# A change to a kernel

A Trainium2 kernel in Tile for eight cores. Each change is traced through the code before it is run; then its result is given, and at the end why.

## The inputs

From the reference program:

~~~python
kernel_name = 'mk_xattn_ffn_d1_seqx_r2_6088c4'
~~~

The reference program's inputs, by name, type and shape, before any split over the cores:

~~~text
x: bfloat16 [2, 2048, 512]
ctx_1024: bfloat16 [2, 128, 512]
mask_Bx1xSxS2_fk0: bfloat16 [2, 1, 2048, 128]
L0_xattn_wq_w: bfloat16 [512, 512]
L0_xattn_wq_b: bfloat16 [512]
L0_xattn_wk_w: bfloat16 [512, 512]
L0_xattn_wk_b: bfloat16 [512]
L0_xattn_wv_w: bfloat16 [512, 512]
L0_xattn_wv_b: bfloat16 [512]
L0_xattn_wo_w: bfloat16 [512, 512]
L0_xattn_wo_b: bfloat16 [512]
L0_ffn_w_freq_real: bfloat16 [512, 512]
L0_ffn_w_freq_imag: bfloat16 [512, 512]
L0_ffn_bias: bfloat16 [512]
~~~

## The kernel

This version passes the check below.

~~~python
import numpy as np
import concourse.bass as bass
import concourse.tile as tile
from concourse import mybir
from concourse.kernels.custom_comms.operand import get_peer_info
from concourse.libnrt import PhysicalAddress, logical_to_physical_core_id
from concourse.masks import make_identity
BF = mybir.dt.bfloat16
F32 = mybir.dt.float32
ACT = mybir.ActivationFunctionType
ALU = mybir.AluOpType
ENG = mybir.EngineType
D = 512
H = 16
HD = 32
ROWS = 512
KEYS = 128
N_CORES = 8
TINY = 1e-36
WARM = 8
LOAD = dict(
    x0=2800, x1=2800, wq=4400, cs=4800, x2=5600, x3=5600, bqk=5650, wk=7200, ms=7950, wv=9550,
    wr=11150, ft=11750, wi=13350, bo=13750, gt=15350, wo=16950, bf=17350,
)
EPS = 1e-5
def input_shard_spec():
    rows = ("core_b", "hbm")
    return {
        "x": ("core_a", rows, None),
        "ctx_1024": ("core_a", None, None),
        "mask_Bx1xSxS2_fk0": ("core_a", None, rows, None),
    }
def _bf16(a):
    import jax.numpy as jnp
    return np.asarray(jnp.asarray(a.astype(np.float32)).astype(jnp.bfloat16))
def _tables():
    k = np.arange(D)
    ang = 2.0 * np.pi * ((k[:, None] * k[None, :]) % D) / D
    C, S = np.cos(ang), np.sin(ang)
    f = np.zeros((4, 128, 2, 2, 192))
    g = np.zeros((2, 128, 4, 512))
    for nb in range(4):
        for par in range(2):
            n = slice(nb * 128 + par, nb * 128 + 128, 2)
            t = np.concatenate([S[:256, n], C[:256, n], -S[:256, n]], axis=1)
            f[nb, :, :, par] = t.reshape(2, 128, 192).transpose(1, 0, 2)
    for jh in range(2):
        j = slice(jh * 256, jh * 256 + 256)
        t = np.concatenate([C[:, j], -S[:, j]], axis=1) / D
        g[jh] = t.reshape(4, 128, 512).transpose(1, 0, 2)
    return _bf16(f), _bf16(g)
ORDER = [
    "ct", "st0", "st1", "rs0", "xh0", "rs1", "xt0", "xh1", "st2", "xe0:ACT", "xt1", "pb", "rs2",
    "pbe:ACT", "q0", "cte:DVE", "st3", "xh2", "xe1:ACT", "q0e:ACT", "k", "mt", "ke:DVE", "rs3",
    "xt2", "xh3", "mte:ACT", "s1", "s0", "e1", "q1", "xe2:DVE", "nz1", "e0", "xt3", "nz0",
    "q1e:ACT", "fr1", "pc1:Pool", "xe3:ACT", "fi0", "v", "ve:ACT", "s3", "pc0:Pool", "q3", "fr0",
    "pa0:Pool", "pa1:Pool", "e3", "nz3", "pb1:Pool", "s2", "fi1", "q3e:ACT", "e2", "q2", "pv1",
    "nz2", "pa3:Pool", "q2e:ACT", "pc3:DVE", "s5", "pb3:Pool", "u00", "xb1", "s4", "u10", "e5",
    "rc1", "pc2:DVE", "pv3", "pb2:Pool", "nz5", "rc3", "u01", "pb0:Pool", "nt1", "s7", "pa2:Pool",
    "e4", "nt3", "ue0:ACT", "pc5:Pool", "nz4", "pv2", "pb5:Pool", "e7", "rc2", "pc4:Pool", "pv0",
    "u11", "pa5:DVE", "rc0", "nt2", "ue1:ACT", "pa4:Pool", "nz7", "nt0", "s6", "a1", "e6", "pv5",
    "pb4:Pool", "m", "rc5", "pv4", "pb7:Pool", "nz6", "rc4", "ae1:ACT", "pc7:Pool", "me:ACT", "b1",
    "nt5", "nt4", "pa7:DVE", "a2", "pv7", "xb2", "ae2:ACT", "x11", "ga", "xb0", "rc7", "a0", "b2",
    "pa6:DVE", "xf1:DVE", "pb6:DVE", "nt7", "pc6:DVE", "ag", "ae0:ACT", "b0", "x12", "pv6", "x10",
    "xf0:Pool", "rc6", "nt6", "c2", "ce2:ACT", "c0", "a3", "ce0:ACT", "ae3:DVE", "c1", "mo2", "mo0",
    "xb3", "ce1:DVE", "b3", "nm0", "d0", "nm2", "mo1", "sq0", "x13", "l20", "c3", "r20", "xf2:Pool",
    "sq2", "xf3:Pool", "l22", "y0", "nm1", "d2", "sq1", "ce3:DVE", "mo3", "l21", "d1", "r22", "nm3",
    "y2", "sq3", "r21", "d3", "y1", "z0", "l23", "z1", "o0", "z2", "r23", "y3", "z3", "o3", "o1",
    "o2",
]
class Plan:
    def __init__(self):
        self.t = {}
    def add(self, name, eng, dur, deps=(), emit=None, at=0, take=None, give=(), alt=None):
        assert name not in self.t, name
        self.t[name] = dict(
            name=name, eng=eng, dur=dur, deps=list(deps), emit=emit, at=at, take=take,
            give=list(give), alt=alt,
        )
    def order(self):
        assert {e.split(":")[0] for e in ORDER} == set(self.t)
        return ORDER
def kernel(tc, ins, outs):
    nc = tc.nc
    x = ins["x"][:, :, :][0].rearrange("(t p) d -> p t d", p=128)
    ctx = ins["ctx_1024"][:, :, :][0]
    mask = ins["mask_Bx1xSxS2_fk0"][:, :, :, :][0, 0].rearrange("(t p) k -> p t k", p=128)
    out = outs[0][:, :, :].rearrange("b s d -> (b s) d")
    ftab_np, gtab_np = _tables()
    ftab = nc.inline_tensor(ftab_np, name="ftab")
    gtab = nc.inline_tensor(gtab_np, name="gtab")
    def wview(name):
        return ins[name][:, :].rearrange("(kb p) d -> p kb d", p=128)
    with (
        tc.tile_pool(name="const", bufs=1) as cp,
        tc.tile_pool(name="work", bufs=2) as wp,
        tc.tile_pool(name="small", bufs=4) as sp,
        tc.tile_pool(name="psc", bufs=2, space=bass.MemoryType.PSUM) as psc,
        tc.tile_pool(name="pctx", bufs=2, space=bass.MemoryType.PSUM) as pctx,
        tc.tile_pool(name="pgen", bufs=2, space=bass.MemoryType.PSUM) as pgen,
        tc.manual_schedule(
            engines={ENG.PE, ENG.Activation, ENG.DVE, ENG.Pool, ENG.SP}
        ),
    ):
        xs = cp.tile([128, 4, D], BF, name="xs")
        cs = cp.tile([128, D], BF, name="cs")
        bqk = cp.tile([8, 128], BF, name="bqk")
        wk = cp.tile([128, 4, D], BF, name="wk")
        wq = cp.tile([128, 4, D], BF, name="wq")
        ms = cp.tile([128, 4, KEYS], BF, name="ms")
        wv = cp.tile([128, 4, D], BF, name="wv")
        bv = cp.tile([1, D], BF, name="bv")
        wr = cp.tile([128, 4, D], BF, name="wr")
        wi = cp.tile([128, 4, D], BF, name="wi")
        bo = cp.tile([128, D], BF, name="bo")
        bf = cp.tile([128, D], BF, name="bf")
        ft = cp.tile([128, 2, 2, 192], BF, name="ft")
        gt = cp.tile([128, 4, 512], BF, name="gt")
        wo = cp.tile([128, 4, D], BF, name="wo")
        nc.sync.dma_start(xs[:, 0:2], x[:, 0:2])
        nc.scalar.dma_start(wq[:], wview("L0_xattn_wq_w"))
        nc.scalar.preload_act_table_set("natural_log_exp_and_others")
        nc.sync.dma_start(cs[:], ctx[:, :])
        nc.sync.dma_start(xs[:, 2:4], x[:, 2:4])
        nc.sync.dma_start(bqk[0:4, :], ins["L0_xattn_wq_b"][:].rearrange("(a b) -> a b", b=128))
        nc.sync.dma_start(bqk[4:8, :], ins["L0_xattn_wk_b"][:].rearrange("(a b) -> a b", b=128))
        nc.sync.dma_start(wk[:], wview("L0_xattn_wk_w"))
        nc.sync.dma_start(ms[:], mask)
        nc.sync.dma_start(bv[:], ins["L0_xattn_wv_b"][:].rearrange("(a b) -> a b", a=1))
        nc.sync.dma_start(wv[:], wview("L0_xattn_wv_w"))
        def load_freq(t, name):
            w = wview(name)
            nc.gpsimd.memset(t[0:1, 0], 0.0)
            nc.sync.dma_start(t[1:128, 0], w[1:128, 0])
            nc.sync.dma_start(t[:, 1:4], w[:, 1:4])
        load_freq(wr, "L0_ffn_w_freq_real")
        pid = nc.sync.partition_id()
        nc.sync.dma_start(
            ft[:], ftab[:, :, :, :, :][bass.ds(pid // 2, 1)].rearrange("a p k r n -> (a p) k r n")
        )
        load_freq(wi, "L0_ffn_w_freq_imag")
        nc.sync.dma_start(bo[:], ins["L0_xattn_wo_b"][:].partition_broadcast(128))
        nc.sync.dma_start(
            gt[:], gtab[:, :, :, :][bass.ds(pid % 2, 1)].rearrange("a p k n -> (a p) k n")
        )
        nc.sync.dma_start(wo[:], wview("L0_xattn_wo_w"))
        nc.sync.dma_start(bf[:], ins["L0_ffn_bias"][:].partition_broadcast(128))
        tiny = cp.tile([128, 128], BF, name="tiny")
        nc.vector.memset(tiny[:], TINY)
        epst = cp.tile([128, 1], F32, name="epst")
        nc.vector.memset(epst[:], EPS)
        mean_w = cp.tile([128, 1], BF, name="mean_w")
        nc.vector.memset(mean_w[:], -1.0 / D)
        one = cp.tile([1, 128], BF, name="one")
        nc.vector.memset(one[:], 1.0)
        va = cp.tile([128, H, HD + 1], BF, name="va")
        nc.vector.memset(va[:], 1.0)
        ident = cp.tile([128, 128], BF, name="ident")
        make_identity(nc, ident[:])
        def keep_warm(n):
            w = psc.tile([128, 512], F32, name="warm", tag="sps")
            for _ in range(n):
                nc.tensor.matmul(
                    w[:], tiny[:], va[:].rearrange("p h d -> p (h d)")[:, 0:512],
                    start=True, stop=True,
                )
        def transposes(src, pool=pgen, tag="gen"):
            pt = pool.tile([128, len(src), 128], BF, name="pt", tag=tag)
            for i, s in enumerate(src):
                nc.tensor.transpose(pt[:, i], s, ident[:])
            return pt
        def blocks(ap):
            return [ap[:, i * 128 : (i + 1) * 128] for i in range(4)]
        def phys(logical):
            return PhysicalAddress.from_phys(logical_to_physical_core_id(logical))
        def engines(src, dst):
            return bin(get_peer_info(src, dst).peer_dma_mask).count("1")
        def sb(name, shape, dtype=BF):
            return cp.tile(shape, dtype, name=name)
        bT = sb("bT", [128, 8], F32)
        cT = sb("cT", [128, 4, KEYS])
        xh = sb("xh", [128, 4, D])
        xT = sb("xT", [128, 4, ROWS])
        qT = sb("qT", [128, 4, ROWS])
        kT = sb("kT", [128, 4, KEYS])
        mT = sb("mT", [128, 4, 128])
        xb = sb("xb", [128, 4, D], F32)
        ctl = sb("ctl", [128, 4, D])
        x1 = sb("x1", [128, 4, D])
        x1b = sb("x1b", [128, 4, D], F32)
        ys = sb("ys", [128, 4, D])
        sdr = sb("sdr", [128, 2, 2, D])
        sdi = sb("sdi", [128, 2, 2, D])
        uT = sb("uT", [128, 4, 256])
        msl = sb("msl", [128, 256])
        mall = sb("mall", [128, N_CORES, 256])
        rx = sb("rx", [128, 4, N_CORES - 1, D])
        P = Plan()
        ps, tl = {}, {}
        def small(name):
            tl[name] = sp.tile([128, 1], F32, name=name, tag=name.rstrip("0123456789"))
            return tl[name]
        def copy_out(dst, src):
            def emit(eng):
                if eng == "ACT":
                    nc.scalar.copy(dst(), src())
                else:
                    nc.vector.tensor_copy(dst(), src())
            return emit
        def evac(name, src, dst, dep=None, act=478, dve=331, view=lambda ap: ap, first="ACT"):
            d = {"ACT": act, "DVE": dve}
            P.add(
                name, first, d[first], [dep or src],
                copy_out(dst, lambda: view(ps[src][:])), give=[src], alt=d,
            )
        def transpose_piece(name, src, pool=pgen, tag="gen"):
            def emit():
                ps[name] = transposes(src(), pool, tag)
            return emit
        P.add("ct", "PE", 430, emit=transpose_piece("ct", lambda: blocks(cs)), at=LOAD["cs"], take="gen")
        evac("cte", "ct", lambda: cT[:])
        def emit():
            ps["pb"] = pctx.tile([128, 8], BF, name="pb", tag="cps")
            nc.tensor.transpose(ps["pb"][:], bqk[:], ident[0:8, 0:8])
        P.add("pb", "PE", 60, emit=emit, at=LOAD["bqk"], take="cps")
        evac("pbe", "pb", lambda: bT[:], act=58, dve=70)
        def emit():
            ps["k"] = pgen.tile([128, 4, KEYS], F32, name="kps", tag="gen")
            for d in range(4):
                for k in range(4):
                    nc.tensor.matmul(
                        ps["k"][:, d], wk[:, k, d * 128 : (d + 1) * 128], cT[:, k],
                        start=(k == 0), stop=(k == 3),
                    )
        P.add("k", "PE", 986, ["cte"], emit, at=LOAD["wk"], take="gen")
        def add_bias(dst, src, b0, n, width):
            nc.vector.tensor_tensor(
                dst, src, bT[:, b0 : b0 + n].unsqueeze(2).broadcast_to([128, n, width]), ALU.add
            )
        def bias_evac(name, src, dst, b0, n, width, first):
            def emit(eng):
                if eng == "DVE":
                    add_bias(dst, ps[src][:], b0, n, width)
                else:
                    for i in range(n):
                        nc.scalar.activation(
                            dst[:, i], ps[src][:, i], ACT.Identity, bias=bT[:, b0 + i : b0 + i + 1]
                        )
            d = {"DVE": 602, "ACT": n * (144 + int(width * 0.833))}
            P.add(name, first, d[first], [src, "pbe"], emit, give=[src], alt=d)
        bias_evac("ke", "k", kT[:], 4, 4, KEYS, "DVE")
        def emit():
            ps["v"] = pgen.tile([128, D], F32, name="vps", tag="gen")
            for k in range(4):
                nc.tensor.matmul(ps["v"][:], cT[:, k], wv[:, k], start=(k == 0), stop=False)
            nc.tensor.matmul(ps["v"][:], one[:], bv[:], start=False, stop=True)
        P.add("v", "PE", 1310, ["cte"], emit, at=LOAD["wv"], take="gen")
        evac(
            "ve", "v", lambda: va[:, :, 0:HD], dve=602,
            view=lambda ap: ap.rearrange("p (h d) -> p h d", h=H),
        )
        P.add(
            "mt", "PE", 264, emit=transpose_piece("mt", lambda: [ms[:, t] for t in range(4)], pctx, "cps"),
            at=LOAD["ms"], take="cps",
        )
        evac("mte", "mt", lambda: mT[:])
        for t in range(4):
            def emit(t=t):
                st = sp.tile([128, 6], F32, name="st", tag="st")
                nc.vector.bn_stats(st[:], xs[:, t])
                tl["mv", t] = sp.tile([128, 2], F32, name="mv", tag="mv")
                nc.vector.bn_aggr(tl["mv", t][:], st[:])
            P.add(f"st{t}", "DVE", 810, emit=emit, at=LOAD[f"x{t}"])
            def emit(t=t):
                nc.scalar.activation(small(f"lnx{t}")[:], tl["mv", t][:, 1:2], ACT.Ln, bias=epst[:])
                nc.scalar.activation(small(f"rsx{t}")[:], tl[f"lnx{t}"][:], ACT.Exp, scale=-0.5)
            P.add(f"rs{t}", "ACT", 430, [f"st{t}"], emit)
            def emit(t=t):
                nc.vector.tensor_scalar(
                    xh[:, t], xs[:, t], tl["mv", t][:, 0:1], tl[f"rsx{t}"][:], ALU.subtract, ALU.mult
                )
            P.add(f"xh{t}", "DVE", 323, [f"rs{t}"], emit)
            P.add(
                f"xt{t}", "PE", 264, [f"xh{t}"],
                transpose_piece(f"xt{t}", lambda t=t: blocks(xh[:, t]), pctx, "cps"), take="cps",
            )
            evac(f"xe{t}", f"xt{t}", lambda t=t: xT[:, :, t * 128 : (t + 1) * 128])
        def q_piece(name, r0, n, blks):
            def emit():
                ps[name] = pgen.tile([128, len(blks), n], F32, name="qps", tag="gen")
                for i, db in enumerate(blks):
                    for k in range(4):
                        nc.tensor.matmul(
                            ps[name][:, i], wq[:, k, db * 128 : (db + 1) * 128], xT[:, k, r0 : r0 + n],
                            start=(k == 0), stop=(k == 3),
                        )
            P.add(
                name, "PE", 1050, [f"xe{t}" for t in range(r0 // 128, (r0 + n) // 128)], emit,
                at=LOAD["wq"], take="gen",
            )
        q_piece("q0", 0, 128, range(4))
        bias_evac("q0e", "q0", qT[:, :, 0:128], 0, 4, 128, "DVE")
        q_piece("q1", 128, 128, range(4))
        bias_evac("q1e", "q1", qT[:, :, 128:256], 0, 4, 128, "DVE")
        q_piece("q2", 256, 256, range(0, 2))
        bias_evac("q2e", "q2", qT[:, 0:2, 256:512], 0, 2, 256, "ACT")
        q_piece("q3", 256, 256, range(2, 4))
        bias_evac("q3e", "q3", qT[:, 2:4, 256:512], 2, 2, 256, "ACT")
        for t in range(4):
            P.add(
                f"xb{t}", "Pool", 1105, [], at=LOAD["bo"],
                emit=lambda t=t: nc.gpsimd.tensor_tensor(xb[:, t], xs[:, t], bo[:], ALU.add),
            )
        for nm, w, sd in (("r", wr, sdr), ("i", wi, sdi)):
            for par, op in enumerate((ALU.add, ALU.subtract)):
                P.add(
                    f"f{nm}{par}", "DVE", 602, [], at=LOAD["w" + nm],
                    emit=lambda w=w, sd=sd, par=par, op=op: nc.vector.tensor_tensor(
                        sd[:, par], w[:, 0:2], w[:, 2:4], op
                    ),
                )
        for op in range(2):
            for o in range(2):
                def emit(op=op, o=o):
                    if o == 0:
                        ps[f"u{op}0"] = pgen.tile([128, 2, 2, 64, 2], F32, name="ups", tag="gen")
                    c = op * 2 + o
                    ob = slice(c * 128, (c + 1) * 128)
                    for par in range(2):
                        dst = ps[f"u{op}0"][:, o, :, :, par]
                        for k in range(2):
                            nc.tensor.matmul(
                                dst, sdr[:, par, k, ob], ft[:, k, par, 64:192],
                                start=(k == 0), stop=False,
                            )
                        for k in range(2):
                            nc.tensor.matmul(
                                dst, sdi[:, par, k, ob], ft[:, k, par, 0:128],
                                start=False, stop=(k == 1),
                            )
                deps = ["fr0", "fr1", "fi0", "fi1"] if o == 0 else [f"u{op}0"]
                P.add(
                    f"u{op}{o}", "PE", 470, deps, emit, at=LOAD["ft"], take="gen" if o == 0 else None
                )
            evac(
                f"ue{op}", f"u{op}0", lambda op=op: uT[:, op * 2 : op * 2 + 2], dep=f"u{op}1", dve=602,
                view=lambda ap: ap.rearrange("p o c n r -> p o (c n r)"),
            )
        def emit():
            ps["m"] = pgen.tile([128, 256], F32, name="mps", tag="gen")
            for o in range(4):
                nc.tensor.matmul(ps["m"][:], uT[:, o, 0:128], gt[:, o, 0:256], start=(o == 0), stop=False)
                nc.tensor.matmul(ps["m"][:], uT[:, o, 128:256], gt[:, o, 256:512], start=False, stop=(o == 3))
        P.add("m", "PE", 1048, ["ue0", "ue1"], emit, at=LOAD["gt"], take="gen")
        evac("me", "m", lambda: msl[:], act=264, dve=335)
        cc_of = []
        def emit():
            cc = cc_of[0]
            for arm in tc.SwitchCoreId([ENG.Pool], n=128):
                rank = arm.logical % N_CORES
                base = arm.logical - rank
                nrecv = 0
                for off in range(1, N_CORES):
                    to = phys(base + (rank + off) % N_CORES)
                    peer = get_peer_info(arm.pa, to)
                    cc.remote_dma(
                        mall[:, rank], msl[:], remote_sem=cc.sems[0],
                        pid=peer.peer_pid, routing_id=peer.peer_routing_id,
                        dma_engine_mask=peer.peer_dma_mask, local_sem=cc.sems[5],
                    )
                    nrecv += engines(to, arm.pa)
                nc.gpsimd.tensor_copy(mall[:, rank], msl[:])
                cc.wait_inc(cc.sems[0], nrecv, acquire=[mall[:]])
        P.add("ga", "Pool", 1000, ["me"], emit)
        P.add("ag", "AG", 3500, ["ga"])
        for i in range(8):
            t, gp = divmod(i, 2)
            def emit(i=i, t=t, gp=gp):
                ps[f"s{i}"] = psc.tile([128, 2, 4, 128], F32, name="sps", tag="sps")
                for blk in range(4):
                    for g in range(2):
                        pr = slice((gp * 2 + g) * 32, (gp * 2 + g) * 32 + 32)
                        nc.tensor.matmul(
                            ps[f"s{i}"][:, g, blk], kT[pr, blk], qT[pr, blk, t * 128 : (t + 1) * 128],
                            start=True, stop=True,
                        )
            q = {0: ["q0e"], 1: ["q1e"], 2: ["q2e", "q3e"], 3: ["q2e", "q3e"]}[t]
            P.add(f"s{i}", "PE", 373, ["ke"] + q, emit, take="sps")
            def emit(i=i):
                tl[f"e{i}"] = wp.tile([128, 8, 128], BF, name="e", tag="e", bufs=8)
                nc.scalar.activation(
                    tl[f"e{i}"][:], ps[f"s{i}"][:].rearrange("p g b r -> p (g b) r"),
                    ACT.Exp, scale=float(HD) ** -0.5,
                )
            P.add(f"e{i}", "ACT", 904, [f"s{i}"], emit)
            def emit(i=i, t=t):
                tl[f"nz{i}"] = wp.tile([128, 8, 128], BF, name="nz", tag="nz", bufs=8)
                nc.vector.scalar_tensor_tensor(
                    tl[f"nz{i}"][:], ps[f"s{i}"][:].rearrange("p g b r -> p (g b) r"), 0.0,
                    mT[:, t].unsqueeze(1).broadcast_to([128, 8, 128]),
                    ALU.not_equal, ALU.mult,
                )
                tl[f"p{i}"] = wp.tile([128, 8, 128], BF, name="p", tag="p", bufs=8)
            P.add(f"nz{i}", "DVE", 1135, [f"e{i}", "mte"], emit, give=[f"s{i}"])
            for nm, a, b, first in (("pa", 0, 2, "DVE"), ("pb", 2, 4, "Pool"), ("pc", 4, 8, "Pool")):
                def emit(eng, i=i, a=a, b=b):
                    e = nc.vector if eng == "DVE" else nc.gpsimd
                    e.tensor_tensor(
                        tl[f"p{i}"][:, a:b], tl[f"e{i}"][:, a:b], tl[f"nz{i}"][:, a:b], ALU.mult
                    )
                d = {"DVE": 67 + (b - a) * 67, "Pool": 60 + (b - a) * 262}
                P.add(f"{nm}{i}", first, d[first], [f"nz{i}"], emit, alt=d)
            def emit(i=i, gp=gp):
                cps = ps[f"pv{i}"] = pctx.tile([128, 4, 2, HD + 1], F32, name="cps", tag="cps")
                vg = va[:].rearrange("p (b r) d -> p b r d", r=4)[:, :, gp * 2 : gp * 2 + 2]
                nc.tensor.matmul(cps[:], tiny[:], vg, start=True, stop=False, skip_group_check=True)
                for g in range(2):
                    for blk in range(4):
                        nc.tensor.matmul(
                            cps[:, blk, g], tl[f"p{i}"][:, g * 4 + blk], vg[:, blk, g],
                            start=False, stop=(g == 1 and blk == 3), skip_group_check=True,
                        )
            P.add(f"pv{i}", "PE", 436, [f"pa{i}", f"pb{i}", f"pc{i}", "ve"], emit, take="cps")
            def emit(i=i):
                tl[f"rc{i}"] = sp.tile([128, 4, 2], F32, name="rc", tag="rc")
                nc.vector.reciprocal(tl[f"rc{i}"][:], ps[f"pv{i}"][:, :, :, HD])
            P.add(f"rc{i}", "DVE", 115, [f"pv{i}"], emit)
            def emit(i=i, t=t, gp=gp):
                nc.vector.tensor_tensor(
                    ctl[:, t].rearrange("p (b r d) -> p b r d", b=4, r=4)[:, :, gp * 2 : gp * 2 + 2],
                    ps[f"pv{i}"][:, :, :, 0:HD],
                    tl[f"rc{i}"][:].unsqueeze(3).broadcast_to([128, 4, 2, HD]),
                    ALU.mult,
                )
            P.add(f"nt{i}", "DVE", 335, [f"rc{i}"], emit, give=[f"pv{i}"])
        def send(t):
            cc = cc_of[0]
            for arm in tc.SwitchCoreId([ENG.Pool, ENG.SP], n=128):
                rank = arm.logical % N_CORES
                base = arm.logical - rank
                root = phys(base)
                if t == 0:
                    nsent = sum(
                        engines(arm.pa, phys(base + (rank + off) % N_CORES))
                        for off in range(1, N_CORES)
                    )
                    cc.wait_inc(
                        cc.sems[5], nsent, acquire_for_writing=[msl[:]], block_collective=True
                    )
                if rank:
                    peer = get_peer_info(arm.pa, root)
                    cc.remote_dma(
                        rx[:, t, rank - 1], ys[:, t], remote_sem=cc.sems[1 + t],
                        pid=peer.peer_pid, routing_id=peer.peer_routing_id,
                        dma_engine_mask=peer.peer_dma_mask,
                    )
                else:
                    total = sum(engines(phys(base + r_), root) for r_ in range(1, N_CORES))
                    cc.wait_inc(cc.sems[1 + t], total, acquire=[rx[:, t]])
                    ov = out.rearrange("(c t p) d -> t p c d", t=4, p=128)
                    nc.sync.dma_start(ov[t][:, 0], ys[:, t])
                    nc.sync.dma_start(ov[t][:, 1:8], rx[:, t])
        for t in range(4):
            P.add(
                f"a{t}", "PE", 264, [f"nt{2 * t}", f"nt{2 * t + 1}"],
                transpose_piece(f"a{t}", lambda t=t: blocks(ctl[:, t])), take="gen",
            )
            tl[f"ae{t}"] = cp.tile([128, 4, 128], BF, name=f"cTt{t}")
            evac(f"ae{t}", f"a{t}", lambda t=t: tl[f"ae{t}"][:])
            def emit(t=t):
                ps[f"b{t}"] = pgen.tile([128, D], F32, name="ops", tag="gen")
                for k in range(4):
                    nc.tensor.matmul(
                        ps[f"b{t}"][:], tl[f"ae{t}"][:, k], wo[:, k], start=(k == 0), stop=(k == 3)
                    )
            P.add(f"b{t}", "PE", 1052, [f"ae{t}"], emit, at=LOAD["wo"], take="gen")
            P.add(
                f"x1{t}", "DVE", 602, [f"b{t}", f"xb{t}"],
                lambda t=t: nc.vector.tensor_tensor(x1[:, t], ps[f"b{t}"][:], xb[:, t], ALU.add),
                give=[f"b{t}"],
            )
            P.add(
                f"xf{t}", "Pool", 1105, [f"x1{t}"],
                lambda eng, t=t: (nc.vector if eng == "DVE" else nc.gpsimd).tensor_tensor(
                    x1b[:, t], x1[:, t], bf[:], ALU.add
                ),
                at=LOAD["bf"], alt={"Pool": 1105, "DVE": 602},
            )
            P.add(
                f"c{t}", "PE", 264, [f"x1{t}"],
                transpose_piece(f"c{t}", lambda t=t: blocks(x1[:, t])), take="gen",
            )
            tl[f"ce{t}"] = cp.tile([128, 4, 128], BF, name=f"x1T{t}")
            evac(f"ce{t}", f"c{t}", lambda t=t: tl[f"ce{t}"][:])
            def emit(t=t):
                ps[f"mo{t}"] = pctx.tile([128, 1], F32, name="nmean_ps", tag="cps")
                for k in range(4):
                    nc.tensor.matmul(
                        ps[f"mo{t}"][:], tl[f"ce{t}"][:, k], mean_w[:], start=(k == 0), stop=(k == 3)
                    )
            P.add(f"mo{t}", "PE", 76, [f"ce{t}"], emit, take="cps")
            P.add(
                f"nm{t}", "ACT", 52, [f"mo{t}"],
                lambda t=t: nc.scalar.copy(small(f"nmean{t}")[:], ps[f"mo{t}"][:]), give=[f"mo{t}"],
            )
            def emit(t=t):
                junk = wp.tile([128, D], BF, name="junk")
                nc.scalar.activation(
                    junk[:], x1[:, t], ACT.Square, bias=tl[f"nmean{t}"][:],
                    accum_out=small(f"ssd{t}")[:],
                )
            P.add(f"sq{t}", "ACT", 740, [f"nm{t}"], emit)
            P.add(
                f"l2{t}", "ACT", 188, [f"sq{t}"],
                lambda t=t: nc.scalar.activation(
                    small(f"lny{t}")[:], tl[f"ssd{t}"][:], ACT.Ln, bias=epst[:], scale=1.0 / D
                ),
            )
            P.add(
                f"r2{t}", "ACT", 95, [f"l2{t}"],
                lambda t=t: nc.scalar.activation(
                    small(f"rsy{t}")[:], tl[f"lny{t}"][:], ACT.Exp, scale=-0.5
                ),
            )
            def emit(t=t):
                ps[f"d{t}"] = pgen.tile([128, D], F32, name="yps", tag="gen")
                for k in range(4):
                    nc.tensor.matmul(
                        ps[f"d{t}"][:], tl[f"ce{t}"][:, k],
                        mall[:, 2 * k : 2 * k + 2].rearrange("p a f -> p (a f)"),
                        start=(k == 0), stop=(k == 3),
                    )
            P.add(f"d{t}", "PE", 1052, [f"ce{t}", "ag"], emit, take="gen")
            P.add(
                f"y{t}", "DVE", 663, [f"d{t}", f"r2{t}", f"xf{t}"],
                lambda t=t: nc.vector.scalar_tensor_tensor(
                    ys[:, t], ps[f"d{t}"][:], tl[f"rsy{t}"][:], x1b[:, t], ALU.mult, ALU.add
                ),
                give=[f"d{t}"],
            )
            P.add(
                f"z{t}", "Pool", 350, [f"y{t}"] + ([f"z{t - 1}"] if t else []),
                lambda t=t: send(t),
            )
            P.add(f"o{t}", "OUT", 2900, [f"z{t}"])
        keep_warm(WARM)
        with tc.collective(
            replica_groups=[list(range(N_CORES))], shared_outs=[mall[:], rx[:]], sems=6
        ) as cc:
            cc_of.append(cc)
            for entry in P.order():
                name, _, eng = entry.partition(":")
                piece = P.t[name]
                if piece["alt"]:
                    piece["emit"](eng or piece["eng"])
                elif piece["emit"]:
                    piece["emit"]()
~~~

## The check

Each version is built for the chip and then run in the instruction-level simulator with its race detector on. The run must end, and the outputs must be finite and agree with the reference within bounds. A version can fail by a data race, a semaphore race, a deadlock, NaN or inf, wrong values, a read of memory that it has not written, or a refusal by the build. The simulator fills memory that was never written with NaN and refuses most reads of bytes that still belong to an earlier tile. Tile gives a tile its slot at its first write; tiles of one tag take their slots in the order in which the code first writes them, while other ready work may be reordered; a deadlock over slots is found when the kernel is built.

## Change 1, to the kernel above

~~~diff
--- before.py
+++ after.py
@@ -17,11 +17,19 @@
 KEYS = 128
 N_CORES = 8
 TINY = 1e-36
+SAFE = 60.0
 WARM = 8
-LOAD = dict(
-    x0=2800, x1=2800, wq=4400, cs=4800, x2=5600, x3=5600, bqk=5650, wk=7200, ms=7950, wv=9550,
-    wr=11150, ft=11750, wi=13350, bo=13750, gt=15350, wo=16950, bf=17350,
+LOADS = (
+    ("x01", 2048), ("wq", 4096), ("cs", 1024), ("x23", 2048), ("bqk", 256), ("wk", 4096),
+    ("ms", 1024), ("wr", 4096), ("ft", 1536), ("wi", 4096), ("wv", 4096), ("gt", 4096), ("bo", 1024),
+    ("wo", 4096), ("bf", 1024),
 )
+LOAD = {}
+_bytes = 0
+for _name, _size in LOADS:
+    _bytes += _size * 128
+    LOAD[_name] = 2000 + _bytes // 360
+LOAD.update(x0=LOAD["x01"], x1=LOAD["x01"], x2=LOAD["x23"], x3=LOAD["x23"])
 EPS = 1e-5
 def input_shard_spec():
     rows = ("core_b", "hbm")
@@ -50,23 +58,24 @@
         g[jh] = t.reshape(4, 128, 512).transpose(1, 0, 2)
     return _bf16(f), _bf16(g)
 ORDER = [
-    "ct", "st0", "st1", "rs0", "xh0", "rs1", "xt0", "xh1", "st2", "xe0:ACT", "xt1", "pb", "rs2",
-    "pbe:ACT", "q0", "cte:DVE", "st3", "xh2", "xe1:ACT", "q0e:ACT", "k", "mt", "ke:DVE", "rs3",
-    "xt2", "xh3", "mte:ACT", "s1", "s0", "e1", "q1", "xe2:DVE", "nz1", "e0", "xt3", "nz0",
-    "q1e:ACT", "fr1", "pc1:Pool", "xe3:ACT", "fi0", "v", "ve:ACT", "s3", "pc0:Pool", "q3", "fr0",
-    "pa0:Pool", "pa1:Pool", "e3", "nz3", "pb1:Pool", "s2", "fi1", "q3e:ACT", "e2", "q2", "pv1",
-    "nz2", "pa3:Pool", "q2e:ACT", "pc3:DVE", "s5", "pb3:Pool", "u00", "xb1", "s4", "u10", "e5",
-    "rc1", "pc2:DVE", "pv3", "pb2:Pool", "nz5", "rc3", "u01", "pb0:Pool", "nt1", "s7", "pa2:Pool",
-    "e4", "nt3", "ue0:ACT", "pc5:Pool", "nz4", "pv2", "pb5:Pool", "e7", "rc2", "pc4:Pool", "pv0",
-    "u11", "pa5:DVE", "rc0", "nt2", "ue1:ACT", "pa4:Pool", "nz7", "nt0", "s6", "a1", "e6", "pv5",
-    "pb4:Pool", "m", "rc5", "pv4", "pb7:Pool", "nz6", "rc4", "ae1:ACT", "pc7:Pool", "me:ACT", "b1",
-    "nt5", "nt4", "pa7:DVE", "a2", "pv7", "xb2", "ae2:ACT", "x11", "ga", "xb0", "rc7", "a0", "b2",
-    "pa6:DVE", "xf1:DVE", "pb6:DVE", "nt7", "pc6:DVE", "ag", "ae0:ACT", "b0", "x12", "pv6", "x10",
-    "xf0:Pool", "rc6", "nt6", "c2", "ce2:ACT", "c0", "a3", "ce0:ACT", "ae3:DVE", "c1", "mo2", "mo0",
-    "xb3", "ce1:DVE", "b3", "nm0", "d0", "nm2", "mo1", "sq0", "x13", "l20", "c3", "r20", "xf2:Pool",
-    "sq2", "xf3:Pool", "l22", "y0", "nm1", "d2", "sq1", "ce3:DVE", "mo3", "l21", "d1", "r22", "nm3",
-    "y2", "sq3", "r21", "d3", "y1", "z0", "l23", "z1", "o0", "z2", "r23", "y3", "z3", "o3", "o1",
-    "o2",
+    "st1", "st0", "rs1", "rs0", "xh1", "xt1", "xh0", "st3", "ct", "xt0", "xe1:ACT", "st2",
+    "cte:ACT", "rs3", "pb", "pbe:ACT", "q1", "q1e:DVE", "k", "xh3", "xe0:ACT", "rs2", "mt", "q0",
+    "xh2", "mte:DVE", "fr0", "xt3", "ke:ACT", "xt2", "kq:ACT", "s2", "xe3:DVE", "xe2:DVE", "s3",
+    "q2", "e2", "q0e:DVE", "e3", "q3", "qq1:Pool", "q2e:ACT", "fi0", "nz2", "mb", "qq0:Pool",
+    "pb2:Pool", "nz3", "q3e:ACT", "qq2:ACT", "fi1", "s4", "fr1", "pc2:Pool", "e4", "pa2:DVE", "s7",
+    "pc3:Pool", "nz4", "e7", "v", "s0", "xb1", "ve:ACT", "nz7", "qq3:ACT", "pv2", "rc2", "u00",
+    "pa4:Pool", "e0", "pb7:DVE", "pa3:Pool", "nt2", "nz0", "s6", "pc7:Pool", "e6", "u01", "pa7:DVE",
+    "qn", "nz6", "qnm", "pb3:Pool", "ue0:ACT", "s5", "pv3", "kn", "rc3", "pv7", "knm", "rc7",
+    "pb0:Pool", "s1", "pa0:Pool", "pc4:Pool", "u10", "e5", "nt3", "nt7", "e1", "u11", "pc0:Pool",
+    "ue1:ACT", "bd", "fl", "nz5", "fle", "nz1", "pb6:Pool", "pv0", "m", "pb4:Pool", "rc0",
+    "pc5:DVE", "pa5:Pool", "a1", "pa6:Pool", "pv4", "nt0", "pb5:Pool", "if", "pv5", "rc4",
+    "pc6:Pool", "ae1:ACT", "me:ACT", "rc5", "nt4", "pa1:Pool", "pb1:Pool", "b1", "pv6", "nt5", "a2",
+    "pc1:DVE", "pv1", "x11", "ae2:DVE", "rc6", "ga", "c1", "rc1", "b2", "nt1", "ce1:ACT", "xb2",
+    "a0", "xb3", "nt6", "xb0", "mo1", "ag", "x12", "nm1", "a3", "ae0:ACT", "ae3:ACT", "sq1", "l21",
+    "b0", "x10", "b3", "x13", "r21", "d1", "c0", "xf1:Pool", "ce0:ACT", "mo0", "nm0", "y1", "z1",
+    "c3", "sq0", "ce3:DVE", "l20", "r20", "d0", "mo3", "i1", "xf0:DVE", "y0", "c2", "xf3:DVE",
+    "nm3", "z0", "ce2:ACT", "mo2", "i0", "d3", "xf2:DVE", "sq3", "l23", "nm2", "r23", "o1", "y3",
+    "o0", "sq2", "z3", "d2", "l22", "i3", "r22", "o3", "y2", "z2", "i2", "o2",
 ]
 class Plan:
     def __init__(self):
@@ -95,6 +104,7 @@
         tc.tile_pool(name="const", bufs=1) as cp,
         tc.tile_pool(name="work", bufs=2) as wp,
         tc.tile_pool(name="small", bufs=4) as sp,
+        tc.tile_pool(name="redo", bufs=1) as rp,
         tc.tile_pool(name="psc", bufs=2, space=bass.MemoryType.PSUM) as psc,
         tc.tile_pool(name="pctx", bufs=2, space=bass.MemoryType.PSUM) as pctx,
         tc.tile_pool(name="pgen", bufs=2, space=bass.MemoryType.PSUM) as pgen,
@@ -120,31 +130,46 @@
         nc.sync.dma_start(xs[:, 0:2], x[:, 0:2])
         nc.scalar.dma_start(wq[:], wview("L0_xattn_wq_w"))
         nc.scalar.preload_act_table_set("natural_log_exp_and_others")
-        nc.sync.dma_start(cs[:], ctx[:, :])
-        nc.sync.dma_start(xs[:, 2:4], x[:, 2:4])
-        nc.sync.dma_start(bqk[0:4, :], ins["L0_xattn_wq_b"][:].rearrange("(a b) -> a b", b=128))
-        nc.sync.dma_start(bqk[4:8, :], ins["L0_xattn_wk_b"][:].rearrange("(a b) -> a b", b=128))
-        nc.sync.dma_start(wk[:], wview("L0_xattn_wk_w"))
-        nc.sync.dma_start(ms[:], mask)
-        nc.sync.dma_start(bv[:], ins["L0_xattn_wv_b"][:].rearrange("(a b) -> a b", a=1))
-        nc.sync.dma_start(wv[:], wview("L0_xattn_wv_w"))
         def load_freq(t, name):
             w = wview(name)
             nc.gpsimd.memset(t[0:1, 0], 0.0)
             nc.sync.dma_start(t[1:128, 0], w[1:128, 0])
             nc.sync.dma_start(t[:, 1:4], w[:, 1:4])
-        load_freq(wr, "L0_ffn_w_freq_real")
-        pid = nc.sync.partition_id()
-        nc.sync.dma_start(
-            ft[:], ftab[:, :, :, :, :][bass.ds(pid // 2, 1)].rearrange("a p k r n -> (a p) k r n")
-        )
-        load_freq(wi, "L0_ffn_w_freq_imag")
-        nc.sync.dma_start(bo[:], ins["L0_xattn_wo_b"][:].partition_broadcast(128))
-        nc.sync.dma_start(
-            gt[:], gtab[:, :, :, :][bass.ds(pid % 2, 1)].rearrange("a p k n -> (a p) k n")
-        )
-        nc.sync.dma_start(wo[:], wview("L0_xattn_wo_w"))
-        nc.sync.dma_start(bf[:], ins["L0_ffn_bias"][:].partition_broadcast(128))
+        pid = []
+        def load(name):
+            if name == "cs":
+                nc.sync.dma_start(cs[:], ctx[:, :])
+            elif name == "x23":
+                nc.sync.dma_start(xs[:, 2:4], x[:, 2:4])
+            elif name == "bqk":
+                nc.sync.dma_start(bqk[0:4, :], ins["L0_xattn_wq_b"][:].rearrange("(a b) -> a b", b=128))
+                nc.sync.dma_start(bqk[4:8, :], ins["L0_xattn_wk_b"][:].rearrange("(a b) -> a b", b=128))
+            elif name == "wk":
+                nc.sync.dma_start(wk[:], wview("L0_xattn_wk_w"))
+            elif name == "ms":
+                nc.sync.dma_start(ms[:], mask)
+            elif name == "wv":
+                nc.sync.dma_start(bv[:], ins["L0_xattn_wv_b"][:].rearrange("(a b) -> a b", a=1))
+                nc.sync.dma_start(wv[:], wview("L0_xattn_wv_w"))
+            elif name == "wr":
+                load_freq(wr, "L0_ffn_w_freq_real")
+                pid.append(nc.sync.partition_id())
+            elif name == "wi":
+                load_freq(wi, "L0_ffn_w_freq_imag")
+            elif name == "ft":
+                tab = ftab[:, :, :, :, :][bass.ds(pid[0] // 2, 1)]
+                nc.sync.dma_start(ft[:], tab.rearrange("a p k r n -> (a p) k r n"))
+            elif name == "gt":
+                tab = gtab[:, :, :, :][bass.ds(pid[0] % 2, 1)]
+                nc.sync.dma_start(gt[:], tab.rearrange("a p k n -> (a p) k n"))
+            elif name == "bo":
+                nc.sync.dma_start(bo[:], ins["L0_xattn_wo_b"][:].partition_broadcast(128))
+            elif name == "bf":
+                nc.sync.dma_start(bf[:], ins["L0_ffn_bias"][:].partition_broadcast(128))
+            elif name == "wo":
+                nc.sync.dma_start(wo[:], wview("L0_xattn_wo_w"))
+        for name, _ in LOADS:
+            load(name)
         tiny = cp.tile([128, 128], BF, name="tiny")
         nc.vector.memset(tiny[:], TINY)
         epst = cp.tile([128, 1], F32, name="epst")
@@ -155,6 +180,12 @@
         nc.vector.memset(one[:], 1.0)
         va = cp.tile([128, H, HD + 1], BF, name="va")
         nc.vector.memset(va[:], 1.0)
+        heads = cp.tile([128, 64], BF, name="heads")
+        nc.gpsimd.memset(heads[:], 0.0)
+        for g in range(4):
+            nc.gpsimd.memset(heads[g * 32 : g * 32 + 32, g:64:20], 1.0)
+        ones = cp.tile([128, 128], BF, name="ones")
+        nc.vector.memset(ones[:], 1.0)
         ident = cp.tile([128, 128], BF, name="ident")
         make_identity(nc, ident[:])
         def keep_warm(n):
@@ -193,6 +224,13 @@
         sdi = sb("sdi", [128, 2, 2, D])
         uT = sb("uT", [128, 4, 256])
         msl = sb("msl", [128, 256])
+        qq = sb("qq", [128, 4, ROWS])
+        kk = sb("kk", [128, 4, KEYS])
+        mb = sb("mb", [128, 4, KEYS])
+        peak = sb("peak", [16, 4], F32)
+        bad16 = sb("bad16", [16, 1])
+        flag = sb("flag", [1, 2], F32)
+        flag_i = sb("flag_i", [1, 1], mybir.dt.int32)
         mall = sb("mall", [128, N_CORES, 256])
         rx = sb("rx", [128, 4, N_CORES - 1, D])
         P = Plan()
@@ -207,10 +245,10 @@
                 else:
                     nc.vector.tensor_copy(dst(), src())
             return emit
-        def evac(name, src, dst, dep=None, act=478, dve=331, view=lambda ap: ap, first="ACT"):
+        def evac(name, src, dst, dep=None, act=478, dve=331, view=lambda ap: ap, first="ACT", also=()):
             d = {"ACT": act, "DVE": dve}
             P.add(
-                name, first, d[first], [dep or src],
+                name, first, d[first], [dep or src, *also],
                 copy_out(dst, lambda: view(ps[src][:])), give=[src], alt=d,
             )
         def transpose_piece(name, src, pool=pgen, tag="gen"):
@@ -373,6 +411,119 @@
                 cc.wait_inc(cc.sems[0], nrecv, acquire=[mall[:]])
         P.add("ga", "Pool", 1000, ["me"], emit)
         P.add("ag", "AG", 3500, ["ga"])
+        def square(name, src, dst, dep, n):
+            def emit(eng):
+                if eng == "ACT":
+                    nc.scalar.activation(dst(), src(), ACT.Square)
+                else:
+                    e = nc.vector if eng == "DVE" else nc.gpsimd
+                    e.tensor_tensor(dst(), src(), src(), ALU.mult)
+            P.add(name, "Pool", 1105, [dep], emit, alt={"Pool": 1105, "ACT": 569, "DVE": 335})
+        square("kq", lambda: kT[:], lambda: kk[:], "ke", 512)
+        square("qq0", lambda: qT[:, :, 0:128], lambda: qq[:, :, 0:128], "q0e", 512)
+        square("qq1", lambda: qT[:, :, 128:256], lambda: qq[:, :, 128:256], "q1e", 512)
+        square("qq2", lambda: qT[:, 0:2, 256:512], lambda: qq[:, 0:2, 256:512], "q2e", 512)
+        square("qq3", lambda: qT[:, 2:4, 256:512], lambda: qq[:, 2:4, 256:512], "q3e", 512)
+        def norms(name, src, n, deps, dur, col):
+            def emit():
+                ps[name] = pgen.tile([16, n], F32, name="nps", tag="gen")
+                for k in range(4):
+                    nc.tensor.matmul(
+                        ps[name][:], heads[:, k * 16 : k * 16 + 16], src[:, k],
+                        start=(k == 0), stop=(k == 3),
+                    )
+            P.add(name, "PE", dur, deps, emit, take="gen")
+            def emit():
+                nc.vector.tensor_reduce(
+                    peak[:, col : col + 1], ps[name][:], mybir.AxisListType.X, ALU.max
+                )
+            P.add(name + "m", "DVE", 70 + int(n * 1.04), [name], emit, give=[name])
+        norms("kn", kk, KEYS, ["kq"], 230, 0)
+        norms("qn", qq, ROWS, [f"qq{i}" for i in range(4)], 870, 1)
+        P.add(
+            "mb", "DVE", 602, [], at=LOAD["ms"],
+            emit=lambda: nc.vector.scalar_tensor_tensor(
+                mb[:], ms[:], 0.0, ms[:], ALU.not_equal, ALU.not_equal
+            ),
+        )
+        def emit():
+            nc.vector.tensor_tensor(peak[:, 2:3], peak[:, 0:1], peak[:, 1:2], ALU.mult)
+            nc.vector.tensor_scalar(
+                bad16[:], peak[:, 2:3], float(SAFE * SAFE * HD), 0.0, ALU.is_le, ALU.is_equal
+            )
+        P.add("bd", "DVE", 250, ["knm", "qnm"], emit)
+        def emit():
+            ps["fl"] = pctx.tile([1, 128], F32, name="fps", tag="cps")
+            for t in range(4):
+                nc.tensor.matmul(ps["fl"][:], ones[:, 0:1], mb[:, t], start=(t == 0), stop=False)
+            nc.tensor.matmul(ps["fl"][:], bad16[:], ones[0:16], start=False, stop=True)
+        P.add("fl", "PE", 300, ["bd", "mb"], emit, take="cps")
+        def emit():
+            nc.vector.tensor_reduce(flag[:, 0:1], ps["fl"][:], mybir.AxisListType.X, ALU.max)
+            nc.vector.tensor_scalar(flag_i[:], flag[:, 0:1], 0.0, None, ALU.is_gt)
+        P.add("fle", "DVE", 330, ["fl"], emit, give=["fl"])
+        bad = []
+        def redo():
+            for i in range(8):
+                t, gp = divmod(i, 2)
+                s_ps = psc.tile([128, 8, 128], F32, name="redo_s", tag="sps")
+                for blk in range(4):
+                    for g in range(2):
+                        pr = slice((gp * 2 + g) * 32, (gp * 2 + g) * 32 + 32)
+                        nc.tensor.matmul(
+                            s_ps[:, g * 4 + blk], qT[pr, blk, t * 128 : (t + 1) * 128], kT[pr, blk],
+                            start=True, stop=True,
+                        )
+                sm = rp.tile([128, 8, 128], F32, name="sm")
+                nc.vector.scalar_tensor_tensor(
+                    sm[:], s_ps[:], float(HD) ** -0.5,
+                    ms[:, t].unsqueeze(1).broadcast_to([128, 8, 128]), ALU.mult, ALU.mult,
+                )
+                zs = rp.tile([128, 8, 128], F32, name="zs")
+                nc.vector.tensor_scalar(zs[:], sm[:], 0.0, -1e9, ALU.is_equal, ALU.mult)
+                nc.vector.tensor_tensor(sm[:], sm[:], zs[:], ALU.add)
+                r = rp.tile([128, 3, 8], F32, name="r")
+                nc.vector.tensor_reduce(r[:, 0], sm[:], mybir.AxisListType.X, ALU.max)
+                nc.vector.tensor_tensor(
+                    sm[:], sm[:], r[:, 0].unsqueeze(2).broadcast_to([128, 8, 128]), ALU.subtract
+                )
+                nc.scalar.activation(sm[:], sm[:], ACT.Exp)
+                nc.vector.tensor_reduce(r[:, 1], sm[:], mybir.AxisListType.X, ALU.add)
+                nc.vector.reciprocal(r[:, 2], r[:, 1])
+                pn = rp.tile([128, 8, 128], BF, name="pn")
+                nc.vector.tensor_tensor(
+                    pn[:], sm[:], r[:, 2].unsqueeze(2).broadcast_to([128, 8, 128]), ALU.mult
+                )
+                p_ps = pgen.tile([128, 8, 128], BF, name="redo_p", tag="gen")
+                for j in range(8):
+                    nc.tensor.transpose(p_ps[:, j], pn[:, j], ident[:])
+                pt = rp.tile([128, 8, 128], BF, name="pt")
+                nc.scalar.copy(pt[:], p_ps[:])
+                c_ps = pgen.tile([128, 4, 2, HD], F32, name="redo_c", tag="gen")
+                for blk in range(4):
+                    for g in range(2):
+                        nc.tensor.matmul(
+                            c_ps[:, blk, g], pt[:, g * 4 + blk], va[:, blk * 4 + gp * 2 + g, 0:HD],
+                            start=True, stop=True,
+                        )
+                if gp == 0:
+                    cn = rp.tile([128, D], BF, name="cn")
+                nc.scalar.copy(
+                    cn[:].rearrange("p (b r d) -> p b r d", b=4, r=4)[:, :, gp * 2 : gp * 2 + 2], c_ps[:]
+                )
+                if gp == 1:
+                    nc.scalar.copy(tl[f"ae{t}"][:, 0], transposes(blocks(cn))[:])
+        def emit():
+            v = nc.values_load(
+                flag_i[0:1, 0:1], engines=[ENG.PE, ENG.Activation, ENG.DVE], min_val=0, max_val=1,
+                skip_runtime_bounds_check_because="the flag is the result of a comparison",
+            )
+            bad.append(v)
+            with tc.If(v != 0):
+                redo()
+        P.add(
+            "if", "IF", 800, ["fle", "q0e", "q1e", "q2e", "q3e", "ke", "ve"], emit, take="sps", give=["if"]
+        )
         for i in range(8):
             t, gp = divmod(i, 2)
             def emit(i=i, t=t, gp=gp):
@@ -400,7 +551,7 @@
                     mT[:, t].unsqueeze(1).broadcast_to([128, 8, 128]),
                     ALU.not_equal, ALU.mult,
                 )
-                tl[f"p{i}"] = wp.tile([128, 8, 128], BF, name="p", tag="p", bufs=8)
+                tl[f"p{i}"] = tl[f"nz{i}"]
             P.add(f"nz{i}", "DVE", 1135, [f"e{i}", "mte"], emit, give=[f"s{i}"])
             for nm, a, b, first in (("pa", 0, 2, "DVE"), ("pb", 2, 4, "Pool"), ("pc", 4, 8, "Pool")):
                 def emit(eng, i=i, a=a, b=b):
@@ -433,26 +584,20 @@
                     ALU.mult,
                 )
             P.add(f"nt{i}", "DVE", 335, [f"rc{i}"], emit, give=[f"pv{i}"])
+        order = []
         def send(t):
             cc = cc_of[0]
+            order.append(t)
             for arm in tc.SwitchCoreId([ENG.Pool, ENG.SP], n=128):
                 rank = arm.logical % N_CORES
                 base = arm.logical - rank
                 root = phys(base)
-                if t == 0:
-                    nsent = sum(
-                        engines(arm.pa, phys(base + (rank + off) % N_CORES))
-                        for off in range(1, N_CORES)
-                    )
-                    cc.wait_inc(
-                        cc.sems[5], nsent, acquire_for_writing=[msl[:]], block_collective=True
-                    )
                 if rank:
                     peer = get_peer_info(arm.pa, root)
                     cc.remote_dma(
                         rx[:, t, rank - 1], ys[:, t], remote_sem=cc.sems[1 + t],
                         pid=peer.peer_pid, routing_id=peer.peer_routing_id,
-                        dma_engine_mask=peer.peer_dma_mask,
+                        dma_engine_mask=peer.peer_dma_mask, local_sem=cc.sems[5],
                     )
                 else:
                     total = sum(engines(phys(base + r_), root) for r_ in range(1, N_CORES))
@@ -460,18 +605,31 @@
                     ov = out.rearrange("(c t p) d -> t p c d", t=4, p=128)
                     nc.sync.dma_start(ov[t][:, 0], ys[:, t])
                     nc.sync.dma_start(ov[t][:, 1:8], rx[:, t])
+                if len(order) == 4:
+                    n = sum(
+                        engines(arm.pa, phys(base + (rank + off) % N_CORES)) for off in range(1, N_CORES)
+                    )
+                    if rank:
+                        n += 4 * engines(arm.pa, root)
+                    cc.wait_inc(
+                        cc.sems[5], n, acquire_for_writing=[msl[:], ys[:]], block_collective=True
+                    )
         for t in range(4):
             P.add(
                 f"a{t}", "PE", 264, [f"nt{2 * t}", f"nt{2 * t + 1}"],
                 transpose_piece(f"a{t}", lambda t=t: blocks(ctl[:, t])), take="gen",
             )
-            tl[f"ae{t}"] = cp.tile([128, 4, 128], BF, name=f"cTt{t}")
-            evac(f"ae{t}", f"a{t}", lambda t=t: tl[f"ae{t}"][:])
+            tl[f"ae{t}"] = cp.tile([128, 2, 4, 128], BF, name=f"cTt{t}")
+            evac(
+                f"ae{t}", f"a{t}",
+                lambda t=t: tl[f"ae{t}"][:, bass.ds(bad[0], 1)].rearrange("p a b k -> p (a b) k"),
+                also=["if"],
+            )
             def emit(t=t):
                 ps[f"b{t}"] = pgen.tile([128, D], F32, name="ops", tag="gen")
                 for k in range(4):
                     nc.tensor.matmul(
-                        ps[f"b{t}"][:], tl[f"ae{t}"][:, k], wo[:, k], start=(k == 0), stop=(k == 3)
+                        ps[f"b{t}"][:], tl[f"ae{t}"][:, 0, k], wo[:, k], start=(k == 0), stop=(k == 3)
                     )
             P.add(f"b{t}", "PE", 1052, [f"ae{t}"], emit, at=LOAD["wo"], take="gen")
             P.add(
@@ -539,10 +697,10 @@
                 give=[f"d{t}"],
             )
             P.add(
-                f"z{t}", "Pool", 350, [f"y{t}"] + ([f"z{t - 1}"] if t else []),
-                lambda t=t: send(t),
-            )
-            P.add(f"o{t}", "OUT", 2900, [f"z{t}"])
+                f"z{t}", "Pool", 350, [f"y{t}"], lambda t=t: send(t),
+            )
+            P.add(f"i{t}", "IN", 2420, [f"z{t}"])
+            P.add(f"o{t}", "OUT", 2900, [f"i{t}"])
         keep_warm(WARM)
         with tc.collective(
             replica_groups=[list(range(N_CORES))], shared_outs=[mall[:], rx[:]], sems=6
~~~

### Trace

1. Hunks in order.
- Constants: `SAFE`; `LOADS` replaces the hand-written `LOAD` times, and wv moves behind wi.
- A new `ORDER`.
- A pool `redo`, bufs=1.
- Loads go through `load(name)` with `pid` as a list.
- Constants `heads`, `ones`; buffers qq, kk, mb, peak, bad16, flag, flag_i.
- `evac` gains `also`.
- Pieces kq, qq0-3, kn, qn, knm, qnm, mb, bd, fl, fle, and an `if` piece around `redo()`, which uses tags "sps" and "gen".
- `p{i}` aliases `nz{i}`; tag "p" goes.
- `send`: the sems[5] wait moves to the fourth call and remote sends gain `local_sem`.
- `ae{t}` becomes [128,2,4,128] with a run-time index; `b` reads half 0.
- z pieces lose their chain; i pieces are added with no emit.

2. Loads. `pid.append(nc.sync.partition_id())` runs in "wr"; `LOADS` has wr before ft and gt, so `pid[0]` exists. The first xs half and wq stay outside, and `load("x01")`/`load("wq")` match no arm. Every other tensor has an arm: cs, x23, bqk, wk, ms, wr, ft, wi, wv with bv, gt, bo, wo, bf. All `LOAD[...]` keys used later (x0-x3 by the update, the rest by name) exist. Nothing is left unwritten.

3. Space. Removed: tag "p", 8 x 2048 = 16384 bytes per partition. Added: qq 4096, kk 1024, mb 1024, heads and ones 384, ae growth 4096, and redo's sm 4096, zs 4096, r 96, pn 2048, pt 2048, cn 1024. That is about 24 KB added, near 8 KB net. Large items: loads 39680, work buffers about 55 KB, rx 28672, e and nz 32768, mall 4096, ae and ce 12288; the whole comes to about 196 KB against about 208 KiB (212992). It fits. PSUM: psc 2 x 2 banks, pctx 2, pgen 2, eight as before. `redo_s` is 4096 bytes, two banks, the same as sps. `redo_p` in BF is 2048 bytes, one bank.

4. Is the detector legal? `heads[g*32:g*32+32, g:64:20]` gives columns g, g+20, g+40, g+60, of which g=0 has 0,20,40,60 and g=3 has 3,23,43,63: block k at columns k*16+4k+g, head k*4+g. Right. `kn` reads `kk[:, k]`, written by kq earlier in `ORDER`; `qn` follows qq0-qq3. `bad16` is (peak <= limit) == 0, so 1 when too large. `mb` compares (m != 0) with m, 0 for a 0/1 mask. `fl` contracts mb over 128 partitions and bad16 over 16, with start only on t=0 and stop last. `peak[:, 0:1]` and `[:, 1:2]` come from knm and qnm before bd. The DVE operands in PSUM are one per instruction; Pool pieces touch only SBUF.

5. In-place p. `pa`, `pb`, `pc` each read and write the same nz columns (0:2, 2:4, 4:8), disjoint ranges, input and output identical. pv reads after all three. No fault here.

6. Does moving the sems[5] wait leave something unordered? z order is z1, z0, z3, z2; `len(order) == 4` holds at z2 only. n counts the seven gather sends plus, for nonzero rank, four sends to root. All these increment sems[5] and all precede the wait in the code. Waiting for the whole sum cannot be met early. msl is written once and ys rows once, so nothing needs the earlier wait. The receiver waits per t on `sems[1 + t]`. Closed.

7. The ae alias. With bad 0, ae evacuates into half 0; with bad 1, redo writes half 0 and ae goes to half 1. `bad[0]` is set in `if`, which precedes ae1, ae2, ae0, ae3 in `ORDER`. Its engines are PE, Activation, DVE, and ae entries are ACT or DVE, so the register exists there.

8. Slots around the `if`, tag by tag. The relevant stretch is: `"m", "pb4:Pool", "rc0", "pc5:DVE", "pa5:Pool", "a1", "pa6:Pool", "pv4", "nt0", "pb5:Pool", "if", "pv5", ... "ae1:ACT", "me:ACT"`.
For "sps", the last tiles are s5 and s1, whose last readers nz5 and nz1 precede `if`. Both slots free up, so `redo_s` finds one.

9. For "gen", bufs=2. Running the list: v (freed by ve), u00 (ue0), qn (qnm), kn (knm), u10 (ue1), all evacuated before `if`. Then `m` allocates a gen tile at its first matmul; its reader is `me`, after `if`. Then `a1` allocates the other through `transposes`; its reader is `ae1`, also after `if`. So at `if` the live gen tiles are m and a1: 2 of 2.

10. What does `redo()` need? At i=0: `p_ps = pgen.tile([128, 8, 128], BF, name="redo_p", tag="gen")`, first written by `nc.tensor.transpose(p_ps[:, j], ...)`, then `c_ps` and another `transposes(blocks(cn))`, all "gen". The third gen tile in order is `redo_p`, and it must wait for m or a1 to be released. A release depends on all of the tile's accessors. a1's reader is `ae1`, whose destination index is `bad[0]` and whose tile ae1 is also written inside the block by `nc.scalar.copy(tl[f"ae{t}"][:, 0], ...)`; it must follow the block. m's reader `me` is an ACT copy that follows `ae1` in the emitted ACT order.

11. Could `me` run before the block? It has no data dependence on `if`. But the kernel stands under `tc.manual_schedule` with PE, Activation, DVE, Pool and SP listed, so ACT keeps the written order, and the block contains ACT work (`nc.scalar.activation(sm...)`) and is one unit that nothing outside can interleave with. `me` is behind both the block and ae1. So redo_p waits for me, me for the end of the block, the block for redo_p. The branch need not be taken: slots are assigned when the block is built. The piece declares only `take="sps"`, so the order's own accounting did not reserve gen. Whether hoisting past the block is allowed is a doubt; the printed scheduling mode speaks against that.

12. Remaining places, briefly. "cps" at fl: pv3 and pv7 are freed by nt3 and nt7 earlier. pv0 and pv4 are held at `if`, with nt0 before it, and redo uses no cps. redo's sm is updated in place with DVE and ACT alternating, tracked by tile. No earlier failure found.

13. Weighing: loads, space, the flag arithmetic, in-place p and sems[5] close. The slot cycle on "gen" at the `if` is met at build, before any simulation, and does not depend on input. The forecast is a deadlock found by the build; the main doubt is whether `me` may be lifted over the block.

Verdict before the run: it deadlocks (chance of passing: 20 in 100).

### Result

The version deadlocked.

~~~text
concourse.bass_interp.DeadlockException: Deadlock detected!
Tile redo_p_682 (needed by I-659, BassTileConditionalBlock from kernel.py::522) is waiting for a slot of tag 'gen' of pool 'pgen' (bufs=2); all of that tag's slots are held by mps_622, pt_636.
If the tiles on a line above must be live at the same time, raise bufs= for their tag or give some of them another tag.
Core 0, ins I-1033, InstMatmult from kernel.py::567 deadlocked waiting for instruction I-659, BassTileConditionalBlock from kernel.py::522 to start in instruction I-1033
Core 0, ins I-1034, InstMatmult from kernel.py::570 deadlocked waiting for instruction I-1033, InstMatmult from kernel.py::567 to start in instruction I-1034
Core 0, ins I-1035, InstMatmult from kernel.py::570 deadlocked waiting for instruction I-1033, InstMatmult from kernel.py::567 to start in instruction I-1035
Core 0, ins I-1035, InstMatmult from kernel.py::570 deadlocked waiting for instruction I-1034, InstMatmult from kernel.py::570 to start in instruction I-1035
Core 0, ins I-1036, InstMatmult from kernel.py::570 deadlocked waiting for instruction I-1035, InstMatmult from kernel.py::570 to start in instruction I-1036
Core 0, ins I-1037, InstMatmult from kernel.py::570 deadlocked waiting for instruction I-1036, InstMatmult from /opt
~~~

## Trying a fix

Steps 9 to 11 found this fault. In the message `mps_622` is the tile of `m`, `pt_636` that of `a1`, and `redo_p_682` the third claimant of `gen`. A repair must enter `if` with free slots: `m` and `a1` belong after it.

~~~diff
--- before.py
+++ after.py
@@ -68,6 +68,6 @@
     "qn", "nz6", "qnm", "pb3:Pool", "ue0:ACT", "s5", "pv3", "kn", "rc3", "pv7", "knm", "rc7",
     "pb0:Pool", "s1", "pa0:Pool", "pc4:Pool", "u10", "e5", "nt3", "nt7", "e1", "u11", "pc0:Pool",
-    "ue1:ACT", "bd", "fl", "nz5", "fle", "nz1", "pb6:Pool", "pv0", "m", "pb4:Pool", "rc0",
-    "pc5:DVE", "pa5:Pool", "a1", "pa6:Pool", "pv4", "nt0", "pb5:Pool", "if", "pv5", "rc4",
+    "ue1:ACT", "bd", "fl", "nz5", "fle", "nz1", "if", "pb6:Pool", "pv0", "m", "pb4:Pool", "rc0",
+    "pc5:DVE", "pa5:Pool", "a1", "pa6:Pool", "pv4", "nt0", "pb5:Pool", "pv5", "rc4",
     "pc6:Pool", "ae1:ACT", "me:ACT", "rc5", "nt4", "pa1:Pool", "pb1:Pool", "b1", "pv6", "nt5", "a2",
     "pc1:DVE", "pv1", "x11", "ae2:DVE", "rc6", "ga", "c1", "rc1", "b2", "nt1", "ce1:ACT", "xb2",
~~~

After `nz1` the last `sps` tiles have been read, and `ue1`, `knm` and `qnm` have freed every `gen` tile, so `redo_p`, `redo_c` and the transposes have both slots. All dependencies of `if` stand earlier. Recounting the later `gen` and `cps` tiles finds each release before the third claim. No space is added; about 197 KB stays in use. The main risk is a fault in the conditional block or the run-time index that the deadlock hid. Chance of passing: 84 in 100.

The patched version passed the check.

The build now schedules the block, so the patch cures the fault for the check; the patched version was not run on a chip. In the PE order `pv0`, `m`, `a1` and `pv4` now stand behind the block. "must enter `if` with free slots" is too strong: another tag could serve. Whether the redo branch ran is not shown.

## Why change 1 failed

The deciding rule is that a tag has `bufs` slots and a tile keeps its slot until its last accessor. It comes from Tile's slot allocation, and the block's tiles need slots whether or not the branch runs. The wait cannot end because `ae1` and `me`, the last accessors of the two held tiles, both stand behind the block in the ACT order. The `also=["if"]` of the `ae` pieces is only recorded in the plan, since the emit loop follows `ORDER` alone. Before the change no block stood between `a1` or `m` and its evacuation, so each later claim found a released slot.

On a chip. The build stops while the instructions are being ordered, so no program exists and nothing reaches a chip.

The trace in hindsight. Steps 9 to 11 decided it: the count of two live "gen" tiles, the third request and the order argument.

Step 12 is false in "pv0 and pv4 are held at `if`": `"nt0"` stands before `"if"` and gives pv0 back, so of those two only pv4 is held. No conclusion hung on it.

Step 11's doubt, whether `me` could be lifted over the block, is settled by the failing run: the tile of `m` was still holding its slot. That step rested on the printed `tc.manual_schedule` call, with its effect assumed.

Step 10 is false in listing `transposes(blocks(cn))` at i=0: that call stands under `if gp == 1`, so it first runs at i=1. The cycle is already closed at `redo_p` and does not need it.

The patched version's pass fits the closed checks on space, the flag and sems[5].

To carry over. When a conditional block is inserted into a fixed piece order and allocates tiles from shared tags, list for each tag the tiles that are first written before the block and whose last reader stands after it, and check that enough of the `bufs` slots remain for what the block allocates.
